# Ordering around the lead-in PSUM reductions, the output tail's row buffers and the final store wait in a sparse-adjacency attention kernel

A Trainium2 kernel in raw Bass, reviewed for correctness before it was run.

## The reference

~~~python
import numpy as np
import jax
import jax.numpy as jnp
def _softmax(x, axis=-1):
    return jax.nn.softmax(x, axis=axis)
def _gelu(x):
    return jax.nn.gelu(x, approximate=True)
def _silu(x):
    return jax.nn.silu(x)
def _sigmoid(x):
    return jax.nn.sigmoid(x)
def _layernorm(x, axis=-1, eps=1e-05):
    m = jnp.mean(x, axis=axis, keepdims=True)
    v = jnp.var(x, axis=axis, keepdims=True)
    return (x - m) / jnp.sqrt(v + eps)
def _scatter_add(tgt, idx, src, axis=0):
    return tgt.at[idx].add(src)
def _segment_sum(src, seg, n):
    return jax.ops.segment_sum(src, seg, n)
kernel_name = 'mk_adj_resnorm_d1_adj_r2_ecdd06'
def setup_inputs(seed: int=0):
    np.random.seed(seed)
    _w = jnp.asarray
    def _rec_inputs():
        import jax
        import jax.numpy as jnp
        _gk = jax.random.key(seed)
        x = 7.22e-05 + 1 * jax.random.normal(jax.random.fold_in(_gk, 1), (4096, 512), jnp.float32)
        _w = (1.0 + jnp.arange(4096, dtype=jnp.float32)) ** (-0.5)
        _w = _w / _w.mean()
        _pij = jnp.clip(0.000488281 * _w[:, None] * _w[None, :], 0.0, 1.0)
        _a = jax.random.uniform(jax.random.fold_in(_gk, 2), (4096, 4096)) < _pij
        _af = _a.astype(jnp.float32)
        adj = _af
        return (x, adj)
    x, adj = _rec_inputs()
    def _L0_gnn_setup():
        import jax, jax.numpy as jnp
        import numpy as np
        N = 4096
        D = 512
        key = jax.random.key(seed)
        ks = jax.random.split(key, 13)
        w_scale = 1.0 / np.sqrt(D)
        inp = {'query': jax.random.normal(ks[0], (N, D), dtype=jnp.float32), 'key': jax.random.normal(ks[1], (N, D), dtype=jnp.float32), 'value': jax.random.normal(ks[2], (N, D), dtype=jnp.float32), 'adj_matrix': jax.random.randint(ks[3], (N, N), 0, 2).astype(jnp.float32), 'Wq': jax.random.normal(ks[4], (D, D), dtype=jnp.float32) * w_scale, 'bq': jax.random.normal(ks[5], (D,), dtype=jnp.float32) * 0.01, 'Wk': jax.random.normal(ks[6], (D, D), dtype=jnp.float32) * w_scale, 'bk': jax.random.normal(ks[7], (D,), dtype=jnp.float32) * 0.01, 'Wv': jax.random.normal(ks[8], (D, D), dtype=jnp.float32) * w_scale, 'bv': jax.random.normal(ks[9], (D,), dtype=jnp.float32) * 0.01, 'Wm': jax.random.normal(ks[10], (D, D), dtype=jnp.float32) * w_scale, 'bm': jax.random.normal(ks[11], (D,), dtype=jnp.float32) * 0.01}
        return inp
    _L0_gnn_all = _L0_gnn_setup()
    _L0_gnn_in = {k: v for k, v in _L0_gnn_all.items() if k in ('key', 'value', 'Wq', 'bq', 'Wk', 'bk', 'Wv', 'bv', 'Wm', 'bm')}
    del _L0_gnn_all
    return {'x': x, 'adj': adj, 'L0_gnn_key': _L0_gnn_in['key'], 'L0_gnn_value': _L0_gnn_in['value'], 'L0_gnn_Wq': _L0_gnn_in['Wq'], 'L0_gnn_bq': _L0_gnn_in['bq'], 'L0_gnn_Wk': _L0_gnn_in['Wk'], 'L0_gnn_bk': _L0_gnn_in['bk'], 'L0_gnn_Wv': _L0_gnn_in['Wv'], 'L0_gnn_bv': _L0_gnn_in['bv'], 'L0_gnn_Wm': _L0_gnn_in['Wm'], 'L0_gnn_bm': _L0_gnn_in['bm']}
def reference(x, adj, L0_gnn_key, L0_gnn_value, L0_gnn_Wq, L0_gnn_bq, L0_gnn_Wk, L0_gnn_bk, L0_gnn_Wv, L0_gnn_bv, L0_gnn_Wm, L0_gnn_bm):
    import jax
    import jax.numpy as jnp
    def _L0_gnn_ref(query, key, value, adj_matrix, Wq, bq, Wk, bk, Wv, bv, Wm, bm):
        import jax, jax.numpy as jnp
        import numpy as np
        N = 4096
        D = 512
        q = query @ Wq.T + bq
        k = key @ Wk.T + bk
        v = value @ Wv.T + bv
        scale = q.shape[0] ** 0.5
        scores = jnp.einsum('nd,md->nm', q, k) / scale
        adj_scores = scores * adj_matrix
        adj_scores = jnp.where(jnp.abs(adj_scores) < 1e-05, -1000000000.0, adj_scores)
        prob = jax.nn.softmax(adj_scores, axis=-1)
        x = jnp.einsum('nm,md->nd', prob, v)
        return x @ Wm.T + bm
    x = _layernorm(x + _L0_gnn_ref(x, L0_gnn_key, L0_gnn_value, adj, L0_gnn_Wq, L0_gnn_bq, L0_gnn_Wk, L0_gnn_bk, L0_gnn_Wv, L0_gnn_bv, L0_gnn_Wm, L0_gnn_bm), axis=-1)
    return x
_drawn_inputs = setup_inputs
def setup_inputs(seed=0):
    import zlib
    import numpy as np
    out = dict(_drawn_inputs(seed))
    spreads = {}
    factors = {'L0_gnn_bq': 61.364, 'L0_gnn_bk': 64.0, 'L0_gnn_bv': 6.99, 'L0_gnn_bm': 6.509}
    for name, (base, spread) in spreads.items():
        noise = np.random.default_rng([zlib.crc32(name.encode()), seed]).standard_normal(out[name].shape)
        drawn = base * np.exp(spread * noise) if base else spread * noise
        out[name] = jnp.asarray(drawn.astype(out[name].dtype))
    for name, factor in factors.items():
        out[name] = (out[name] * factor).astype(out[name].dtype)
    return out
~~~

## The kernel before

This version failed with a data race:

~~~text
PsumBankConflict: PSUM bank conflict (core 0): PE WRITE(bank2) and the earlier Activation READ(bank2) both use PSUM bank 2, partitions 0-31, and nothing orders them: the earlier instruction is Activation instruction #40 and engine PE is only synchronized with Activation instructions through #39. Two engines may not access one 2048-byte PSUM bank within the same 32-partition quadrant at the same time, reads included and whether or not their bytes overlap (here partitions 0-127 on Activation and 0-127 on PE): the bank is one single-ported RAM per partition and the hardware does not arbitrate. On trn2 the NEFF runs to completion and NRT reports TRAINIUM_NC_ERROR_TYPE_PSUM_COLLISION (NRT_EXEC_COMPLETED_WITH_ERR, code 1004), a colliding read can return corrupted data and a colliding Activation or DVE write is mostly dropped; measured for every pairing of a PE write, an Activation read or write and a DVE read or write in one block, clean across quadrants and across banks. Order the two with a semaphore wait, or put them on different banks. (neuron-cc's scheduler fences such pairs, in a pass concourse does not run; Tile serializes the accesses to each PSUM bank.)
Prior Instruction I-3476 : ACT Activation out=[dt.float32@qT_set:R[Activation_tmp_3474][[16384, 128], [1, 512]]] in=[dt.float32@bank2_set:[[512, 128], [1, 512]], dt.float32@kv_set+7298:[[9216, 128], [1, 1]], 1, 0] func=ActivationFunctionType.Identity  update:S[q_sb]++1
[cut]
~~~

~~~python
from contextlib import ExitStack, contextmanager
import concourse.bass as bass
from concourse import mybir
F32 = mybir.dt.float32
BF16 = mybir.dt.bfloat16
I32 = mybir.dt.int32
ALU = mybir.AluOpType
ACT = mybir.ActivationFunctionType
AX_X = mybir.AxisListType.X
P = 128
N = 4096
D = 512
DC = D // P
T = N // P
HT = T // 2
G8 = P // HT
GK = N // G8
CH = 3
SLOTS = CH * P
GS = SLOTS // G8
SPC = P // G8
MAXR = -(-GK // GS)
NB = N // 512
HALVES = 2 * T
KV = 3
INV_SCALE = 1.0 / float(N) ** 0.5
MASKED = -1e9
TINY = 1e-5
C_ID = 0
C_DESC = C_ID + P
C_GRP = C_DESC + GK
C_SEL = C_GRP + P
C_BK = C_SEL + HT
C_BA = C_BK + 1
C_THR = C_BA + T
C_NEG = C_THR + MAXR
C_EPS = C_NEG + 1
C_B = C_EPS + 1
C_ALL = C_B + 3 * DC
@contextmanager
def strided(eng, start, stop, step):
    with eng.Fori(0, (stop - start) // step) as m:
        yield m * step + start
def build(nc, adj_tiles, adj_cols, kv_rows, value, x, xT, wq, wk, wv, wmT, bm, consts, out):
    with ExitStack() as ctx:
        def sb(name, shape, dt=F32):
            return ctx.enter_context(nc.sbuf_tensor(name, shape, dt))
        def sem(name):
            return ctx.enter_context(nc.semaphore(name))
        bank = [ctx.enter_context(nc.psum_tensor(f"bank{i}", [P, 512], F32)) for i in range(8)]
        cst = sb("cst", [P, C_ALL])
        ident = cst[:, C_ID:C_ID + P]
        descending = cst[:, C_DESC:C_DESC + GK]
        group_mask = cst[:, C_GRP:C_GRP + P].rearrange("p (g s) -> p g s", g=G8)
        tile_select = cst[:, C_SEL:C_SEL + HT]
        qT = sb("qT", [P, DC, N])
        G = sb("G", [P, DC, D])
        beta = sb("beta", [P, D])
        vsum = sb("vsum", [P, D])
        ones = sb("ones", [P, P])
        left = sb("left", [P, 2, GK])
        c_cols = sb("c_cols", [P, T])
        c_rows = sb("c_rows", [P, P])
        slots = sb("slots", [P, 2, GS])
        index = sb("index", [P, T, 2 * CH], I32)
        neg_max = sb("neg_max", [P, T])
        denom = sb("denom", [P, T])
        small = sb("small", [P, 64])
        rounds_i = sb("rounds_i", [1, 1], I32)
        O = sb("O", [P, T, D])
        o_flat = O[:, :, :].rearrange("p t d -> p (t d)")
        adj_buf = [o_flat[:, i * 2048:(i + 1) * 2048] for i in range(4)]
        joined = [o_flat[:, 8192 + i * 1024:8192 + (i + 1) * 1024].bitcast(BF16) for i in range(2)]
        xT_buf = [o_flat[:, 10240 + i * 2048:10240 + (i + 1) * 2048].rearrange("p (d n) -> p d n", d=DC)
                  for i in range(2)]
        v_buf = [o_flat[:, 14336 + i * 1024:14336 + (i + 1) * 1024] for i in range(2)]
        kv = sb("kv", [P, KV, CH, 2 * D])
        kv_flat = kv[:, :, :, :].rearrange("p b c d -> p (b c d)")
        w_left = kv_flat[:, 0:2048].rearrange("p (e d) -> p e d", e=DC)
        w_right = kv_flat[:, 2048:4096].rearrange("p (e d) -> p e d", e=DC)
        M = kv_flat[:, 4096:6144].rearrange("p (a d) -> p a d", a=DC)
        v_acc = kv_flat[:, 6144:7168]
        one_hot = kv_flat[:, 7168:7168 + 128].bitcast(BF16)
        u_col = kv_flat[:, 7296:7300]
        w_col = kv_flat[:, 7300:7304]
        kappa = kv_flat[:, 7304:7305]
        beta_row = kv_flat[0:1, 7344:7344 + D]
        bm_row = kv_flat[0:1, 7856:7856 + D]
        adj_g = sb("adj_g", [P, KV, CH, P])
        keyT = sb("keyT", [P, CH, D])
        zero_row = keyT[:, 2, :]
        prodT = sb("prodT", [P, 2, SLOTS])
        score = sb("score", [P, SLOTS])
        prob = sb("prob", [P, SLOTS])
        is_tiny = prob
        probT = sb("probT", [P, 2, SLOTS])
        c_diag = sb("c_diag", [P, 2, P])
        index_now = sb("index_now", [P, KV, 2 * CH], I32)
        chunk_max = sb("chunk_max", [P, 2])
        new_max = sb("new_max", [P, 2])
        alpha = sb("alpha", [P, 2])
        p_rest = sb("p_rest", [P, 2])
        p_sum = sb("p_sum", [P, 2])
        l_add = sb("l_add", [P, 2])
        spread = [prodT[:, i, 0:P].rearrange("p (g s) -> p g s", g=G8) for i in range(2)]
        x_buf = [kv_flat[:, i * 512:(i + 1) * 512] for i in range(4)]
        on_buf = [kv_flat[:, 3072 + i * 512:3072 + (i + 1) * 512] for i in range(2)]
        onT_buf = [kv_flat[:, 4096 + i * 512:4096 + (i + 1) * 512].rearrange("p (a r) -> p a r", a=DC)
                   for i in range(2)]
        y_buf = [kv_flat[:, 5120 + i * 512:5120 + (i + 1) * 512] for i in range(2)]
        fin_buf = [kv_flat[:, 6144 + i * 512:6144 + (i + 1) * 512] for i in range(2)]
        stats = kv_flat[:, 7168:7180].rearrange("p (b s) -> p b s", b=2)
        mean_var = kv_flat[:, 7184:7188].rearrange("p (b s) -> p b s", b=2)
        std = kv_flat[:, 7192:7194]
        rstd = kv_flat[:, 7200:7202]
        p_all = small[:, 0:T]
        r_denom = denom
        cst_in = sem("cst_in")
        passed = sem("passed")
        weights_in = sem("weights_in")
        weights2_in = sem("weights2_in")
        bm_in = sem("bm_in")
        filled = sem("filled")
        prep_ps = sem("prep_ps")
        prep_sb = sem("prep_sb")
        adj_in = [sem(f"adj_in{i}") for i in range(4)]
        xT_in = [sem(f"xT_in{i}") for i in range(2)]
        v_in = [sem(f"v_in{i}") for i in range(2)]
        v_added = sem("v_added")
        joined_sb = sem("joined_sb")
        joined_used = sem("joined_used")
        q_ps = sem("q_ps")
        q_sb = sem("q_sb")
        c_ps = sem("c_ps")
        c_sb = sem("c_sb")
        left_sb = sem("left_sb")
        lead_sb = sem("lead_sb")
        lead_ps = sem("lead_ps")
        kv_zeroed = sem("kv_zeroed")
        o_zeroed = sem("o_zeroed")
        rounds_ready = sem("rounds_ready")
        took = sem("took")
        spread_sb = sem("spread_sb")
        spread_ps = sem("spread_ps")
        index_ready = sem("index_ready")
        index_copied = sem("index_copied")
        gathered = [sem(f"gathered{i}") for i in range(KV)]
        keyT_ps = sem("keyT_ps")
        keyT_sb = sem("keyT_sb")
        c_ready = sem("c_ready")
        score_ps = sem("score_ps")
        prodT_sb = sem("prodT_sb")
        prod_ps = sem("prod_ps")
        abs_sb = sem("abs_sb")
        tiny_sb = sem("tiny_sb")
        masked = sem("masked")
        max_sb = sem("max_sb")
        new_max_sb = sem("new_max_sb")
        exp_sb = sem("exp_sb")
        weight_sb = sem("weight_sb")
        sum_sb = sem("sum_sb")
        state_sb = sem("state_sb")
        probT_ps = sem("probT_ps")
        probT_sb = sem("probT_sb")
        pv_ps = sem("pv_ps")
        o_sb = sem("o_sb")
        rest_sb = sem("rest_sb")
        end_sb = sem("end_sb")
        end_exp = sem("end_exp")
        end_l = sem("end_l")
        x_in = [sem(f"x_in{i}") for i in range(4)]
        xb_sb = sem("xb_sb")
        on_sb = sem("on_sb")
        onT_ps = sem("onT_ps")
        onT_sb = sem("onT_sb")
        y_ps = sem("y_ps")
        y_sb = sem("y_sb")
        stats_sb = sem("stats_sb")
        mean_sb = sem("mean_sb")
        std_sb = sem("std_sb")
        rstd_sb = sem("rstd_sb")
        fin_sb = sem("fin_sb")
        stored = [sem(f"stored{i}") for i in range(2)]
        FILLS = 9
        TAKES = 4 * GS // 8
        x_tiles = x.rearrange("(r t) d -> t r d", t=T)
        out_tiles = out.rearrange("(r t) d -> t r d", t=T)
        v_rows = value.rearrange("(b p k) d -> b p (k d)", p=P, k=2)
        def one(ap, i):
            return ap[bass.ds(i, 1)].rearrange("a p n -> p (a n)")
        def cols(ap, start, n):
            return ap[:, bass.ds(start, n)]
        def wait_apart(eng, s, value):
            eng.wait_ge(s, value)
            eng.sem_inc(passed, 1)
        def tile_steps(eng, step):
            step(0, 0, 0, True, False, False)
            step(1, 0, 1, True, True, False)
            with eng.Fori(0, (T - 2) // 6) as m:
                for j in range(6):
                    step(m * 6 + (2 + j), m * 2 + (2 + j) // KV, 2 + j, True, True, True)
            step(T, T // KV, T % 6, False, True, True)
            step(T + 1, (T + 1) // KV, (T + 1) % 6, False, False, True)
        def super_rounds(eng):
            eng.wait_ge(rounds_ready, 1)
            n = eng.value_load(rounds_i[0:1, 0:1], min_val=1, max_val=MAXR)
            return eng.Fori(0, n)
        IN_BUF = [len(range(b, T, KV)) for b in range(KV)]
        block = ctx.enter_context(nc.Block())
        @block.sync
        def _(sp):
            sp.dma_start(cst[:, :], consts).then_inc(cst_in, 16)
            sp.dma_start(w_left, wq.rearrange("(e p) d -> p e d", p=P)).then_inc(weights_in, 16)
            sp.dma_start(w_right, wk.rearrange("(e p) d -> p e d", p=P)).then_inc(weights_in, 16)
            sp.dma_start(bm_row, bm).then_inc(bm_in, 16)
            with strided(sp, 0, NB, 2) as nb:
                for j in range(2):
                    sp.wait_ge(c_ps, nb + (j + 1))
                    sp.dma_start(xT_buf[j], xT[bass.ds(nb + j, 1)].rearrange("a p d n -> p (a d) n")
                                 ).then_inc(xT_in[j], 16)
                    for i in range(2):
                        sp.wait_ge(v_added, nb * 2 + (2 * j + i + 1))
                        sp.dma_start(v_buf[i], one(v_rows, nb * 2 + (2 * j + i))).then_inc(v_in[i], 16)
                    for i in range(8):
                        sp.wait_ge(joined_sb, nb * 8 + (8 * j + i + 1))
                        sp.dma_start(adj_buf[i % 4], one(adj_tiles, nb * 8 + (8 * j + i))
                                     ).then_inc(adj_in[i % 4], 16)
            sp.wait_ge(end_sb, 1)
            for i in range(4):
                sp.dma_start(x_buf[i], x_tiles[i]).then_inc(x_in[i], 16)
            def store(t, s):
                sp.wait_ge(fin_sb, t + 1)
                sp.dma_start(one(out_tiles, t), fin_buf[s % 2]).then_inc(stored[s % 2], 16)
            with strided(sp, 0, T - 4, 4) as t:
                for j in range(4):
                    store(t + j, j)
                    sp.dma_start(x_buf[j], one(x_tiles, t + (j + 4))).then_inc(x_in[j], 16)
            for t in range(T - 4, T):
                store(t, t)
            for i in range(2):
                sp.wait_ge(stored[i], 16 * (T // 2))
        @block.gpsimd
        def _(pool):
            nc.gpsimd.memset(v_acc, 0.0).then_inc(v_added, 2)
            with strided(pool, 0, 2 * NB, 2) as b:
                for j in range(2):
                    pool.wait_ge(v_in[j], b * 8 + 16)
                    pool.wait_ge(v_added, b + (j + 2))
                    nc.gpsimd.tensor_tensor(v_acc, v_acc, v_buf[j], ALU.add).then_inc(v_added, 1)
            pool.wait_ge(lead_ps, 1)
            pool.wait_ge(c_sb, NB + 2)
            pool.wait_ge(joined_sb, HALVES + 4)
            nc.gpsimd.memset(kv_flat, 0.0).then_inc(kv_zeroed, 1)
            nc.gpsimd.memset(O[:, 0:HT, :], 0.0).then_inc(o_zeroed, 1)
            with super_rounds(pool) as r:
                wait_apart(pool, index_ready, r * (2 * CH) + 2 * CH)
                pool.wait_ge(kv_zeroed, 1)
                def gather(t, b, wait):
                    if wait:
                        wait_apart(pool, pv_ps, r * T + (t - (KV - 1)))
                    nc.gpsimd.tensor_copy(index_now[:, b, :], index[:, bass.ds(t, 1), :].rearrange("p a c -> p (a c)")
                                          ).then_inc(index_copied, 1)
                    wait_apart(pool, index_copied, r * T + (t + 1))
                    for c in range(CH):
                        pool.indirect_dma_start(
                            adj_g[:, b, c, :], None, adj_cols,
                            bass.IndirectOffsetOnAxis(index_now[:, b, CH + c:CH + c + 1], 0),
                        ).then_inc(gathered[b], 16)
                        pool.indirect_dma_start(
                            kv[:, b, c, :], None, kv_rows,
                            bass.IndirectOffsetOnAxis(index_now[:, b, c:c + 1], 0),
                            bounds_check=N - 1, oob_is_err=False,
                        ).then_inc(gathered[b], 16)
                for t in range(KV + 2):
                    gather(t, t % KV, t >= KV)
                with strided(pool, KV + 2, T, KV) as t:
                    for j in range(KV):
                        gather(t + j, (KV + 2 + j) % KV, True)
            pool.wait_ge(end_sb, 1)
            with strided(pool, 0, T, 4) as t:
                for j in range(4):
                    pool.wait_ge(x_in[j], t * 4 + 16)
                    nc.gpsimd.tensor_tensor(x_buf[j], x_buf[j], beta[:, :], ALU.add).then_inc(xb_sb, 1)
        @block.tensor
        def _(pe):
            pe.sem_inc(joined_used, 2)
            pe.sem_inc(c_ps, 2)
            pe.wait_ge(cst_in, 16)
            pe.wait_ge(filled, FILLS)
            pe.wait_ge(weights_in, 32)
            for a in range(DC):
                for e in range(DC):
                    mm = nc.tensor.matmul(bank[4 + a][:, :], w_left[:, e, a * P:(a + 1) * P], w_right[:, e, :],
                                          start=(e == 0), stop=(e == DC - 1))
                mm.then_inc(prep_ps, 1)
            bias = [cst[:, C_B + i * DC:C_B + (i + 1) * DC] for i in range(3)]
            for n, (w, b) in enumerate(((w_right, 0), (w_left, 1))):
                for a in range(DC):
                    for e in range(DC):
                        mm = nc.tensor.matmul(bank[2][:, n * DC + a:n * DC + a + 1], w[:, e, a * P:(a + 1) * P],
                                              bias[b][:, e:e + 1], start=(e == 0), stop=(e == DC - 1))
                mm.then_inc(prep_ps, 1)
            nc.tensor.matmul(bank[3][:, 0:DC], ones[:, :], small[:, 0:DC], start=True, stop=True
                             ).then_inc(prep_ps, 1)
            pe.wait_ge(weights2_in, 32)
            pe.wait_ge(prep_sb, DC + 3)
            for a in range(DC):
                for e in range(DC):
                    mm = nc.tensor.matmul(bank[4 + a][:, :], w_left[:, e, a * P:(a + 1) * P], w_right[:, e, :],
                                          start=(e == 0), stop=(e == DC - 1))
                mm.then_inc(prep_ps, 1)
            for e in range(DC):
                mm = nc.tensor.matmul(bank[2][0:1, :], bias[2][:, e:e + 1], w_right[:, e, :],
                                      start=(e == 0), stop=(e == DC - 1))
            mm.then_inc(prep_ps, 1)
            pe.wait_ge(prep_sb, 2 * DC + 4)
            nc.tensor.matmul(bank[3][:, :], ones[0:1, :], beta_row, start=True, stop=True).then_inc(prep_ps, 1)
            pe.wait_ge(prep_sb, 2 * DC + 5)
            for h in range(2):
                nc.tensor.matmul(bank[h][:, 0:P], one_hot[:, P:2 * P], one_hot[:, P:2 * P], start=True, stop=False,
                                 skip_group_check=True)
                with strided(pe, h * NB // 2, (h + 1) * NB // 2, 2) as nb:
                    for j in range(2):
                        pe.wait_ge(xT_in[j], nb * 8 + 16)
                        for a in range(DC):
                            pe.wait_ge(q_sb, nb * DC + (DC * j + a + 1))
                            for d in range(DC):
                                mm = nc.tensor.matmul(bank[2 + a % 2][:, :], M[:, d, a * P:(a + 1) * P],
                                                      xT_buf[j][:, d, :], start=(d == 0), stop=(d == DC - 1))
                            mm.then_inc(q_ps, 1)
                            for hh in range(2):
                                k = 2 * (DC * j + a) + hh
                                wait_apart(pe, joined_sb, nb * 8 + (k + 5))
                                for gg in range(G8 // 2):
                                    m = (DC * j + a) * G8 + hh * (G8 // 2) + gg
                                    at = (127 - m + h * (NB // 2) * DC * G8) - nb * (DC * G8)
                                    mm = nc.tensor.matmul(bank[h][:, :], cols(one_hot, at, P),
                                                          joined[hh][:, gg * GK:(gg + 1) * GK],
                                                          start=False, stop=False, skip_group_check=True)
                                mm.then_inc(joined_used, 1)
                        pe.wait_ge(c_sb, nb + (j + 1))
                        for k in range(4):
                            for d in range(DC):
                                mm = nc.tensor.matmul(bank[4 + j][:, k:k + 1],
                                                      xT_buf[j][:, d, k * P:(k + 1) * P], w_col[:, d:d + 1],
                                                      start=(d == 0), stop=(d == DC - 1))
                        mm.then_inc(c_ps, 1)
            pe.wait_ge(v_added, 2 + 2 * NB)
            for k in range(2):
                mm = nc.tensor.matmul(bank[2][:, :], ones[:, :], v_acc[:, k * D:(k + 1) * D],
                                      start=(k == 0), stop=(k == 1))
            mm.then_inc(lead_ps, 1)
            pe.wait_ge(c_sb, NB + 2)
            nc.tensor.transpose(bank[3][0:T, 0:P], c_cols[:, :], ident).then_inc(lead_ps, 1)
            pe.wait_ge(lead_sb, 5)
            nc.tensor.matmul(bank[4][0:1, 0:P], small[:, 42:43], ident, start=True, stop=True).then_inc(lead_ps, 1)
            with super_rounds(pe) as r:
                for k in range(2 * CH):
                    pe.wait_ge(spread_sb, r * (2 * CH) + (k + 1))
                    mm = nc.tensor.matmul(bank[5][:, k * HT:(k + 1) * HT],
                                          spread[k % 2].rearrange("p g s -> p (g s)"), tile_select,
                                          start=True, stop=True)
                    mm.then_inc(spread_ps, 1)
                wait_apart(pe, index_ready, r * (2 * CH) + 2 * CH)
                def step(t, third, s, new, mid, old):
                    n, p = r * T + t, s % 2
                    def keys(c):
                        if not (s < 1 and c < 2):
                            pe.wait_ge(keyT_sb, n * CH + (c - 1))
                        ps = bank[4 + (s * CH + c) % 2]
                        for a in range(DC):
                            mm = nc.tensor.transpose(ps[:, a * P:(a + 1) * P], kv[:, s % KV, c, a * P:(a + 1) * P],
                                                     ident)
                        mm.then_inc(keyT_ps, 1)
                    def scores(c):
                        pe.wait_ge(keyT_sb, n * CH + (c + 1))
                        ps = bank[6 + p][:, c * P:(c + 1) * P]
                        for a in range(DC):
                            nc.tensor.matmul(ps, keyT[:, c, a * P:(a + 1) * P], cols(qT[:, a, :], t * P, P),
                                             start=(a == 0), stop=False)
                        return nc.tensor.matmul(ps, ones[:, :], c_diag[:, p, :], start=False, stop=True)
                    if new:
                        pe.wait_ge(gathered[s % KV], (r * IN_BUF[s % KV] + (third + 1)) * (32 * CH))
                        keys(0)
                        keys(1)
                    if old:
                        pe.wait_ge(probT_sb, n - 1)
                        if s >= 4:
                            pe.wait_ge(o_sb, n - 3)
                        for c in range(CH):
                            mm = nc.tensor.matmul(bank[2 + p][:, :], probT[:, p, c * P:(c + 1) * P],
                                                  kv[:, (s - 2) % KV, c, D:2 * D], start=(c == 0), stop=(c == CH - 1))
                        mm.then_inc(pv_ps, 1)
                    if mid:
                        pe.wait_ge(prodT_sb, n)
                        if s >= 2:
                            pe.wait_ge(masked, n - 1)
                        for c in range(CH):
                            mm = nc.tensor.transpose(bank[0][:, c * P:(c + 1) * P],
                                                     prodT[:, 1 - p, c * P:(c + 1) * P], ident)
                        mm.then_inc(prod_ps, 1)
                    if new:
                        pe.wait_ge(c_ready, n + 1)
                        if s >= 2:
                            pe.wait_ge(prodT_sb, n - 1)
                        scores(0)
                        keys(2)
                        scores(1)
                        scores(2).then_inc(score_ps, 1)
                    if mid:
                        pe.wait_ge(weight_sb, n)
                        if s >= 2:
                            pe.wait_ge(probT_sb, n - 1)
                        for c in range(CH):
                            mm = nc.tensor.transpose(bank[1][:, c * P:(c + 1) * P], prob[:, c * P:(c + 1) * P], ident)
                        mm.then_inc(probT_ps, 1)
                tile_steps(pe, step)
            def out_step(t, s, new, old):
                if new:
                    pe.wait_ge(on_sb, t + 1)
                    if s >= 2:
                        pe.wait_ge(onT_sb, t - 1)
                    for a in range(DC):
                        mm = nc.tensor.transpose(bank[4 + s % 2][:, a * P:(a + 1) * P],
                                                 on_buf[s % 2][:, a * P:(a + 1) * P], ident)
                    mm.then_inc(onT_ps, 1)
                if old:
                    pe.wait_ge(onT_sb, t)
                    if s >= 3:
                        pe.wait_ge(y_sb, t - 2)
                    for a in range(DC):
                        mm = nc.tensor.matmul(bank[6 + s % 2][:, :], onT_buf[(s - 1) % 2][:, a, :], G[:, a, :],
                                              start=(a == 0), stop=(a == DC - 1))
                    mm.then_inc(y_ps, 1)
            for t in range(4):
                out_step(t, t, True, t >= 1)
            with strided(pe, 4, T, 4) as t:
                for j in range(4):
                    out_step(t + j, 4 + j, True, True)
            out_step(T, 4, False, True)
        @block.scalar
        def _(act):
            act.sem_inc(q_sb, 2)
            act.sem_inc(c_sb, 2)
            act.wait_ge(prep_ps, DC + 2)
            act.dma_start(w_left, wv.rearrange("(e p) d -> p e d", p=P)).then_inc(weights2_in, 16)
            act.dma_start(w_right, wmT.rearrange("(e p) d -> p e d", p=P)).then_inc(weights2_in, 16)
            act.wait_ge(prep_sb, DC + 3)
            with strided(act, 0, NB, 2) as nb:
                for j in range(2):
                    for a in range(DC):
                        act.wait_ge(q_ps, nb * DC + (DC * j + a + 1))
                        nc.scalar.activation(cols(qT[:, a, :], nb * 512 + 512 * j, 512), bank[2 + a % 2][:, :],
                                             ACT.Identity, bias=u_col[:, a:a + 1]).then_inc(q_sb, 1)
                    act.wait_ge(c_ps, nb + (j + 3))
                    nc.scalar.activation(cols(c_cols, nb * 4 + 4 * j, 4), bank[4 + j][:, 0:4],
                                         ACT.Identity, bias=kappa).then_inc(c_sb, 1)
            act.wait_ge(lead_ps, 1)
            with act.Fori(HT, T) as t:
                nc.scalar.activation(O[:, bass.ds(t, 1), :].rearrange("p a d -> p (a d)"), zero_row, ACT.Copy
                                     ).then_inc(o_zeroed, 1)
            with super_rounds(act) as r:
                act.wait_ge(index_ready, r * (2 * CH) + 2 * CH)
                def size_of_scores(n):
                    act.wait_ge(prod_ps, n)
                    nc.scalar.activation(is_tiny[:, :], bank[0][:, 0:SLOTS], ACT.Abs).then_inc(abs_sb, 1)
                def step(t, third, s, new, mid, old):
                    n, p = r * T + t, s % 2
                    if new:
                        for c in range(CH):
                            act.wait_ge(keyT_ps, n * CH + (c + 1))
                            if s >= 1:
                                act.wait_ge(score_ps, n)
                            nc.scalar.activation(keyT[:, c, :], bank[4 + (s * CH + c) % 2][:, :], ACT.Copy
                                                 ).then_inc(keyT_sb, 1)
                            if mid and c == 1:
                                size_of_scores(n)
                    if mid:
                        if not new:
                            size_of_scores(n)
                        q = 1 - p
                        act.wait_ge(new_max_sb, n)
                        nc.scalar.activation(alpha[:, q:q + 1], cols(neg_max, t - 1, 1), ACT.Exp,
                                             bias=new_max[:, q:q + 1], scale=-1.0).then_inc(exp_sb, 1)
                        nc.scalar.activation(p_rest[:, q:q + 1], cst[:, C_NEG:C_NEG + 1], ACT.Exp,
                                             bias=new_max[:, q:q + 1]).then_inc(exp_sb, 1)
                        nc.scalar.activation(prob[:, :], score[:, :], ACT.Exp, bias=new_max[:, q:q + 1],
                                             accum_out=p_sum[:, q:q + 1]).then_inc(exp_sb, 1)
                        act.wait_ge(probT_ps, n)
                        if s >= 3:
                            act.wait_ge(pv_ps, n - 2)
                        nc.scalar.activation(probT[:, q, :], bank[1][:, 0:SLOTS], ACT.Copy).then_inc(probT_sb, 1)
                tile_steps(act, step)
            act.wait_ge(rest_sb, 1)
            nc.scalar.activation(p_all, neg_max[:, :], ACT.Exp, bias=cst[:, C_NEG:C_NEG + 1]).then_inc(end_exp, 1)
            def out_step(t, s, new, old):
                if new:
                    act.wait_ge(onT_ps, t + 1)
                    if s >= 2:
                        act.wait_ge(y_ps, t - 1)
                    nc.scalar.activation(onT_buf[s % 2].rearrange("p a r -> p (a r)"), bank[4 + s % 2][:, :], ACT.Copy
                                         ).then_inc(onT_sb, 1)
                if old:
                    act.wait_ge(mean_sb, t - 1)
                    nc.scalar.activation(std[:, s % 2:s % 2 + 1], mean_var[:, s % 2, 1:2], ACT.Sqrt,
                                         bias=cst[:, C_EPS:C_EPS + 1]).then_inc(std_sb, 1)
            for t in range(4):
                out_step(t, t, True, t >= 2)
            with strided(act, 4, T, 4) as t:
                for j in range(4):
                    out_step(t + j, 4 + j, True, True)
            out_step(T, 4, False, True)
            out_step(T + 1, 5, False, True)
        @block.vector
        def _(dve):
            dve.sem_inc(joined_sb, 4)
            dve.sem_inc(stored[0], 16)
            dve.sem_inc(stored[1], 16)
            nc.vector.memset(ones[:, :], 1.0).then_inc(filled, 1)
            nc.vector.memset(zero_row, 0.0).then_inc(filled, 1)
            nc.vector.memset(c_rows[:, :], 0.0).then_inc(filled, 1)
            nc.vector.memset(neg_max[:, :], -MASKED).then_inc(filled, 1)
            nc.vector.memset(denom[:, :], 0.0).then_inc(filled, 1)
            nc.vector.memset(one_hot, 0.0).then_inc(filled, 1)
            nc.vector.memset(kappa, 0.0).then_inc(filled, 1)
            dve.wait_ge(filled, 7)
            nc.vector.memset(one_hot[:, 127:128], 1.0).then_inc(filled, 1)
            dve.wait_ge(cst_in, 16)
            nc.vector.tensor_tensor(small[:, 0:DC], cst[:, C_B:C_B + DC], cst[:, C_B + DC:C_B + 2 * DC], ALU.mult
                                    ).then_inc(filled, 1)
            for a in range(DC):
                dve.wait_ge(prep_ps, a + 1)
                nc.vector.tensor_scalar(M[:, a, :], bank[4 + a][:, :], INV_SCALE, None, ALU.mult).then_inc(prep_sb, 1)
            dve.wait_ge(prep_ps, DC + 2)
            nc.vector.tensor_scalar(u_col, bank[2][:, 0:DC], INV_SCALE, None, ALU.mult).then_inc(prep_sb, 1)
            nc.vector.tensor_scalar(w_col, bank[2][:, DC:2 * DC], INV_SCALE, None, ALU.mult).then_inc(prep_sb, 1)
            dve.wait_ge(prep_ps, DC + 3)
            nc.vector.tensor_scalar(small[:, 8:8 + DC], bank[3][:, 0:DC], INV_SCALE, 0.0, ALU.mult, ALU.add,
                                    accum_out=kappa).then_inc(prep_sb, 1)
            for a in range(DC):
                dve.wait_ge(prep_ps, DC + 4 + a)
                nc.vector.tensor_copy(G[:, a, :], bank[4 + a][:, :]).then_inc(prep_sb, 1)
            dve.wait_ge(prep_ps, 2 * DC + 4)
            dve.wait_ge(bm_in, 16)
            nc.vector.tensor_tensor(beta_row, bank[2][0:1, :], bm_row, ALU.add).then_inc(prep_sb, 1)
            dve.wait_ge(prep_ps, 2 * DC + 5)
            nc.vector.tensor_copy(beta[:, :], bank[3][:, :]).then_inc(prep_sb, 1)
            with dve.Fori(0, HALVES // 4) as k:
                for i in range(4):
                    dve.wait_ge(adj_in[i], k * 16 + 16)
                    dve.wait_ge(joined_used, k * 4 + (i + 1))
                    nc.vector.tensor_scalar(joined[i % 2], adj_buf[i], 0.0, None, ALU.not_equal
                                            ).then_inc(joined_sb, 1)
            dve.wait_ge(joined_used, HALVES + 2)
            for h in range(2):
                nc.vector.scalar_tensor_tensor(left[:, h, :], bank[h][:, :], 0.0, descending, ALU.is_gt, ALU.mult
                                               ).then_inc(lead_sb, 1)
            dve.wait_ge(lead_sb, 2)
            for h in range(2):
                nc.vector.tensor_scalar(keyT[:, h, :], left[:, h, :], 0.0, 0.0, ALU.is_gt, ALU.add,
                                        accum_out=small[:, 40 + h:41 + h]).then_inc(lead_sb, 1)
            dve.wait_ge(lead_sb, 4)
            nc.vector.tensor_tensor(small[:, 42:43], small[:, 40:41], small[:, 41:42], ALU.max).then_inc(lead_sb, 1)
            dve.wait_ge(lead_ps, 1)
            nc.vector.tensor_copy(vsum[:, :], bank[2][:, :]).then_inc(lead_sb, 1)
            dve.wait_ge(lead_ps, 2)
            nc.vector.tensor_copy(c_rows[0:T, :], bank[3][0:T, 0:P]).then_inc(lead_sb, 1)
            dve.wait_ge(lead_ps, 3)
            nc.vector.tensor_reduce(small[0:1, 43:44], bank[4][0:1, 0:P], AX_X, ALU.max).then_inc(lead_sb, 1)
            dve.wait_ge(lead_sb, 8)
            nc.vector.tensor_scalar(small[0:1, 44:44 + MAXR], cst[0:1, C_THR:C_THR + MAXR], small[0:1, 43:44], 0.0,
                                    ALU.is_lt, ALU.add, accum_out=small[0:1, 60:61]).then_inc(lead_sb, 1)
            dve.wait_ge(lead_sb, 9)
            nc.vector.tensor_copy(rounds_i[:, :], small[0:1, 60:61]).then_inc(rounds_ready, 1)
            with super_rounds(dve) as r:
                k = 0
                for h in range(2):
                    for i in range(0, GS, 8):
                        if k:
                            wait_apart(dve, took, r * TAKES + k)
                        nc.vector.max(slots[:, h, i:i + 8], left[:, h, :]).then_inc(took, 1)
                        wait_apart(dve, took, r * TAKES + (k + 1))
                        nc.vector.match_replace(left[:, h, :], slots[:, h, i:i + 8], left[:, h, :], 0.0
                                                ).then_inc(took, 1)
                        k += 2
                for c in range(CH):
                    for h in range(2):
                        k = 2 * c + h
                        if k >= 2:
                            dve.wait_ge(spread_ps, r * (2 * CH) + (k - 1))
                        nc.vector.tensor_tensor(spread[k % 2], group_mask,
                                                slots[:, h, c * SPC:(c + 1) * SPC].unsqueeze(1)
                                                .broadcast_to([P, G8, SPC]), ALU.mult).then_inc(spread_sb, 1)
                dve.wait_ge(spread_ps, r * (2 * CH) + 2 * CH)
                for c in range(CH):
                    v = bank[5][:, c * T:(c + 1) * T]
                    nc.vector.tensor_scalar(index[:, :, c], v, -float(G8), cst[:, C_BK:C_BK + 1], ALU.mult, ALU.add
                                            ).then_inc(index_ready, 1)
                    nc.vector.scalar_tensor_tensor(index[:, :, CH + c], v, -float(G8 * T), cst[:, C_BA:C_BA + T],
                                                   ALU.mult, ALU.add).then_inc(index_ready, 1)
                dve.wait_ge(o_zeroed, 1 + HT)
                def step(t, third, s, new, mid, old):
                    n, p = r * T + t, s % 2
                    if new:
                        nc.vector.tensor_scalar(c_diag[:, p, :], c_rows[:, :], cols(ident, t, 1), None, ALU.mult
                                                ).then_inc(c_ready, 1)
                    if old:
                        dve.wait_ge(pv_ps, n - 1)
                        acc = O[:, bass.ds(t - 2, 1), :].rearrange("p a d -> p (a d)")
                        nc.vector.scalar_tensor_tensor(acc, acc, alpha[:, p:p + 1], bank[2 + p][:, :],
                                                       ALU.mult, ALU.add).then_inc(o_sb, 1)
                    if mid:
                        q = 1 - p
                        dve.wait_ge(prod_ps, n)
                        prod = bank[0][:, 0:SLOTS]
                        dve.wait_ge(abs_sb, n)
                        nc.vector.tensor_scalar(is_tiny[:, :], is_tiny[:, :], TINY, MASKED, ALU.is_lt, ALU.mult
                                                ).then_inc(tiny_sb, 1)
                        dve.wait_ge(tiny_sb, n)
                        nc.vector.tensor_tensor(score[:, :], is_tiny[:, :], prod, ALU.add).then_inc(masked, 1)
                        dve.wait_ge(masked, n)
                        nc.vector.tensor_reduce(chunk_max[:, q:q + 1], score[:, :], AX_X, ALU.max, negate=True
                                                ).then_inc(max_sb, 1)
                        dve.wait_ge(max_sb, n)
                        nc.vector.tensor_tensor(new_max[:, q:q + 1], chunk_max[:, q:q + 1], cols(neg_max, t - 1, 1),
                                                ALU.min).then_inc(new_max_sb, 1)
                        dve.wait_ge(exp_sb, n * 3)
                        nc.vector.tensor_scalar(prob[:, :], prob[:, :], p_rest[:, q:q + 1], None, ALU.subtract
                                                ).then_inc(weight_sb, 1)
                        nc.vector.scalar_tensor_tensor(l_add[:, q:q + 1], p_rest[:, q:q + 1], -float(SLOTS),
                                                       p_sum[:, q:q + 1], ALU.mult, ALU.add).then_inc(sum_sb, 1)
                        dve.wait_ge(sum_sb, n)
                        l = cols(denom, t - 1, 1)
                        nc.vector.scalar_tensor_tensor(l, l, alpha[:, q:q + 1], l_add[:, q:q + 1],
                                                       ALU.mult, ALU.add).then_inc(state_sb, 1)
                        nc.vector.tensor_copy(cols(neg_max, t - 1, 1), new_max[:, q:q + 1]).then_inc(state_sb, 1)
                    if new:
                        dve.wait_ge(score_ps, n + 1)
                        nc.vector.tensor_tensor(prodT[:, p, :], bank[6 + p][:, 0:SLOTS],
                                                adj_g[:, s % KV, :, :].rearrange("p c r -> p (c r)"), ALU.mult
                                                ).then_inc(prodT_sb, 1)
                tile_steps(dve, step)
                dve.wait_ge(o_sb, r * T + T)
                dve.wait_ge(state_sb, r * (2 * T) + 2 * T)
            dve.sem_inc(rest_sb, 1)
            dve.sem_inc(end_sb, 1)
            dve.wait_ge(end_exp, 1)
            nc.vector.scalar_tensor_tensor(denom[:, :], p_all, float(N), denom[:, :], ALU.mult, ALU.add
                                           ).then_inc(end_l, 1)
            dve.wait_ge(end_l, 1)
            nc.vector.reciprocal(r_denom[:, :], denom[:, :]).then_inc(end_l, 1)
            dve.wait_ge(end_l, 2)
            def out_step(t, s, new, mid, old):
                if new:
                    if s >= 2:
                        dve.wait_ge(onT_ps, t - 1)
                    nc.vector.scalar_tensor_tensor(on_buf[s % 2], vsum[:, :], cols(p_all, t, 1),
                                                   O[:, bass.ds(t, 1), :].rearrange("p a d -> p (a d)"),
                                                   ALU.mult, ALU.add).then_inc(on_sb, 1)
                if mid:
                    b = s % 2
                    dve.wait_ge(y_ps, t - 1)
                    dve.wait_ge(xb_sb, t - 1)
                    nc.vector.scalar_tensor_tensor(y_buf[b], bank[6 + (s + 1) % 2][:, :], cols(r_denom, t - 2, 1),
                                                   x_buf[(s - 2) % 4], ALU.mult, ALU.add).then_inc(y_sb, 1)
                    dve.wait_ge(y_sb, t - 1)
                    nc.vector.bn_stats(stats[:, b, :], y_buf[b]).then_inc(stats_sb, 1)
                    wait_apart(dve, stats_sb, t - 1)
                    nc.vector.bn_aggr(mean_var[:, b, :], stats[:, b, :]).then_inc(mean_sb, 1)
                if old:
                    b = (s - 3) % 2
                    dve.wait_ge(std_sb, t - 2)
                    nc.vector.reciprocal(rstd[:, b:b + 1], std[:, b:b + 1]).then_inc(rstd_sb, 1)
                    dve.wait_ge(rstd_sb, t - 2)
                    dve.wait_ge(stored[b], (t - s) * 8 + (16 * ((s - 3) // 2) + 16))
                    nc.vector.tensor_scalar(fin_buf[b], y_buf[b], mean_var[:, b, 0:1], rstd[:, b:b + 1],
                                            ALU.subtract, ALU.mult).then_inc(fin_sb, 1)
            for t in range(4):
                out_step(t, t, True, t >= 2, t >= 3)
            with strided(dve, 4, T, 4) as t:
                for j in range(4):
                    out_step(t + j, 4 + j, True, True, True)
            for t in range(T, T + 3):
                out_step(t, t, False, t < T + 2, True)
def layout(adj, key, value, x, Wq, Wk, Wv, Wm, bq, bk, bv, bm):
    import numpy as np
    a = adj.reshape(P, T, GK, 2, G8 // 2)
    const = np.zeros((P, C_ALL), np.float32)
    p = np.arange(P)
    const[:, C_ID:C_ID + P] = np.eye(P)
    const[:, C_DESC:C_DESC + GK] = GK - np.arange(GK)
    const[:, C_GRP:C_GRP + P] = (p % G8)[:, None] == (p // SPC)[None, :]
    const[:, C_SEL:C_SEL + HT] = (p // G8)[:, None] == np.arange(HT)[None, :]
    const[:, C_BK] = N + p // SPC
    const[:, C_BA:C_BA + T] = (T * (N + p // SPC))[:, None] + np.arange(T)[None, :]
    const[:, C_THR:C_THR + MAXR] = np.array([-1] + [GS * q for q in range(1, MAXR)])
    const[:, C_NEG] = MASKED
    const[:, C_EPS] = 1e-5
    for i, b in enumerate((bq, bk, bv)):
        const[:, C_B + i * DC:C_B + (i + 1) * DC] = b.reshape(DC, P).T
    return {
        "adj_tiles": np.ascontiguousarray(a.transpose(1, 3, 0, 4, 2)).reshape(HALVES, P, N // 2),
        "adj_cols": np.concatenate([adj.reshape(P, T, N).transpose(2, 1, 0).reshape(N * T, P),
                                    np.zeros((G8 * T, P), adj.dtype)]),
        "kv_rows": np.concatenate([key, value], axis=1),
        "value": value,
        "x": x,
        "xT": np.ascontiguousarray(x.reshape(P, NB, T // NB, DC, P).transpose(1, 4, 3, 2, 0)).reshape(NB, P, DC, 512),
        "wq": Wq, "wk": Wk, "wv": Wv, "wmT": np.ascontiguousarray(Wm.T),
        "bm": bm.reshape(1, D),
        "consts": const,
    }
def kernel(x, adj, L0_gnn_key, L0_gnn_value, L0_gnn_Wq, L0_gnn_bq, L0_gnn_Wk, L0_gnn_bk, L0_gnn_Wv, L0_gnn_bv,
           L0_gnn_Wm, L0_gnn_bm):
    import numpy as np
    import concourse.bacc as bacc
    from concourse.bass_utils import run_bass_kernel_spmd
    given = [np.asarray(i) for i in (adj, L0_gnn_key, L0_gnn_value, x, L0_gnn_Wq, L0_gnn_Wk, L0_gnn_Wv, L0_gnn_Wm,
                                     L0_gnn_bq, L0_gnn_bk, L0_gnn_bv, L0_gnn_bm)]
    arrays = layout(*given)
    nc = bacc.Bacc("TRN2", target_bir_lowering=False, num_devices=1)
    args = {n: nc.dram_tensor(n, a.shape, mybir.dt.from_np(a.dtype), kind="ExternalInput").ap()
            for n, a in arrays.items()}
    out = nc.dram_tensor("out", (N, D), F32, kind="ExternalOutput").ap()
    build(nc, out=out, **args)
    r = run_bass_kernel_spmd(nc, [arrays], core_ids=[0])
    return r.results[0]["out"]
~~~

## The change

The kernel computes masked graph attention by picking, for each 128-row tile, only the columns that hold an edge, gathering their key and value rows, and running an online softmax before a residual layernorm. This revision makes TensorE wait for all of ScalarE's PSUM evacuations before it reuses banks 2 and 3 for the value sum and the transposed row constants. It makes VectorE wait for the earlier normalised row before refilling the same `y_buf`. It also makes the final wait count the 16 preset on each `stored` semaphore, so that the last stores have landed when the kernel ends.

~~~diff
--- before.py
+++ after.py
@@ -237,9 +237,9 @@
                     sp.dma_start(x_buf[j], one(x_tiles, t + (j + 4))).then_inc(x_in[j], 16)
             for t in range(T - 4, T):
                 store(t, t)
             for i in range(2):
-                sp.wait_ge(stored[i], 16 * (T // 2))
+                sp.wait_ge(stored[i], 16 * (T // 2) + 16)
         @block.gpsimd
         def _(pool):
             nc.gpsimd.memset(v_acc, 0.0).then_inc(v_added, 2)
             with strided(pool, 0, 2 * NB, 2) as b:
@@ -345,13 +345,13 @@
                                                       xT_buf[j][:, d, k * P:(k + 1) * P], w_col[:, d:d + 1],
                                                       start=(d == 0), stop=(d == DC - 1))
                         mm.then_inc(c_ps, 1)
             pe.wait_ge(v_added, 2 + 2 * NB)
+            pe.wait_ge(c_sb, NB + 2)
             for k in range(2):
                 mm = nc.tensor.matmul(bank[2][:, :], ones[:, :], v_acc[:, k * D:(k + 1) * D],
                                       start=(k == 0), stop=(k == 1))
             mm.then_inc(lead_ps, 1)
-            pe.wait_ge(c_sb, NB + 2)
             nc.tensor.transpose(bank[3][0:T, 0:P], c_cols[:, :], ident).then_inc(lead_ps, 1)
             pe.wait_ge(lead_sb, 5)
             nc.tensor.matmul(bank[4][0:1, 0:P], small[:, 42:43], ident, start=True, stop=True).then_inc(lead_ps, 1)
             with super_rounds(pe) as r:
@@ -660,8 +660,10 @@
                 if mid:
                     b = s % 2
                     dve.wait_ge(y_ps, t - 1)
                     dve.wait_ge(xb_sb, t - 1)
+                    if s >= 4:
+                        dve.wait_ge(fin_sb, t - 3)
                     nc.vector.scalar_tensor_tensor(y_buf[b], bank[6 + (s + 1) % 2][:, :], cols(r_denom, t - 2, 1),
                                                    x_buf[(s - 2) % 4], ALU.mult, ALU.add).then_inc(y_sb, 1)
                     dve.wait_ge(y_sb, t - 1)
                     nc.vector.bn_stats(stats[:, b, :], y_buf[b]).then_inc(stats_sb, 1)
~~~

## The check

The check is the build for the chip, then a run in the instruction-level simulator with its race detector on. The run must end, and the outputs must be finite and agree with the reference within bounds. The ways it can end:

A. it passes
B. a data race: two accesses to the same memory (SBUF, PSUM or DRAM) that nothing orders, a PSUM bank conflict among them
C. a semaphore race: a wait that different increments can meet, or an increment or clear that is not ordered with a wait and can change what the wait sees
D. deadlock or hang: instructions wait on each other for ever, whether the build finds the cycle, the simulator stops, or the run times out
E. NaN or inf turns up in an output or on the way
F. wrong values: finite, but they differ from the reference by more than the check allows
G. a read of memory that was never written or still holds another tile's data, or an access out of bounds
H. the build refuses the kernel: no space, an operand or instruction that the hardware rules do not allow, or a check of the builder such as low-precision accumulation
I. the chip stops the program with an error

## The review, before the run

**Reported bank.** The last `q_sb` wait on PE is 6·4+4+3+1 = 32. The preset is 2, so only 30 of the 32 evacuations were covered, and the 31st reads bank 2. `pe.wait_ge(c_sb, NB + 2)` now precedes the bank 2 matmul. It needs 2 + 8 = 10, and the last increment is a ScalarE instruction issued after every q evacuation. Banks 2, 3, 4 and 5 are all free of ScalarE reads at that point. No cycle forms, because ScalarE needs only `q_ps` and `c_ps`, which PE has already given.

**Stores.** `stored[i]` starts at 16 and gets 16 stores of 16, which makes 272 = `16 * (T // 2) + 16`. The `fin_buf` wait gives 16, 32, 32, 48 for s = 4..7 and advances 32 per four tiles, so one store per buffer is in flight. The preset is ordered before any store through `fin_sb`.

**y_buf.** Step t writes tile t-2 over tile t-4, whose `fin` ran in step t-1 and left `fin_sb` at t-3. The new wait asks for exactly t-3. At t = 2 and 3 both buffers are fresh. At t = 32 and 33 it asks 29 and 30, both reached. It also orders `rstd` and `mean_var` reuse. `stats` reuse is ordered through `mean_sb`, ScalarE and `std_sb`.

**Least trusted: the static `s` guards in the six-step loop.** Every later trip drops some waits again at s = 2 and 3.
- `if s >= 4: pe.wait_ge(o_sb, n - 3)` is missing at t = 8, 9, 14 and so on. PE waited for `weight_sb` of step t-1, which VectorE issues after the o update of step t-2. Banks 2 and 3 are safe.
- `if s >= 3: act.wait_ge(pv_ps, n - 2)` is missing at t = 8 and so on. `probT_ps` n is raised after PE's product for tile t-3, so `probT` is safe.

**Other PSUM banks in the loop.**
- Bank 0: ScalarE's `Abs` precedes VectorE through `abs_sb`; PE rewrites after `masked` n-1.
- Bank 1: PE rewrites after `probT_sb` n-1.
- Banks 4 and 5: chunk i waits for `keyT_sb` i-1. Bank 5's index reads precede `index_ready`, on which PE waits.
- Banks 6 and 7: guarded by `prodT_sb` n-1, and in the tail by `y_sb` t-2.

**SBUF reuse.**
- `kv_flat` and O are cleared only after `lead_ps` 1, `c_sb` 10 and `joined_sb` 68 on GpSimd. ScalarE's half of O follows `lead_ps` 1, by which time PE has observed the joined, x and value consumers.
- The `o_zeroed` wait is 1 + 16, the exact total.
- A gather into a reused buffer waits until tile t-3's product is done. That covers `kv`, `adj_g` and `index_now`.
- `gathered[b]` counts 96 per tile, with 11, 11 and 10 uses per round.
- `prob`, `score`, `alpha`, `new_max` and `p_sum` are each ordered by `exp_sb`, `new_max_sb` or `probT_ps`.

**A second round.** Slots are 48 per group, and mean load is about 30 to 36, so a second round is possible. VectorE waits for `o_sb` and `state_sb` totals before rebuilding indices, and GpSimd, TensorE and ScalarE wait for `index_ready`. The step number n uses r·T.

**Values.**
- A slot code v gives column N + g - 8v = 8k + g. Empty slots give N + g, which the bounds check skips. Their adjacency rows are the appended zeros.
- Skipped rows hold zeros or finite old data, so no NaN enters.
- Rows without edges give prob - p_rest = 0, denominator N and the plain value mean, as the reference does.
- The folding of Wq with Wk and Wv with Wm, the bias terms and the layernorm agree algebraically.

**Remaining doubt.** The stage after the old failure has no evidence of running. The preset on a DMA semaphore departs from the Trainium skill's DMA page, which wants such a semaphore at zero on first use. The arithmetic here is nevertheless consistent.

A 0.79, B 0.08, C 0.03, D 0.02, E 0.01, F 0.04, G 0.01, H 0.01, I 0.01

Forecast: A

## The result

The version passed the check.

## Why

**Bank 2, the place that failed before.** The failing pair was a PE write and an Activation read of bank 2. The read's bias is at `kv_set+7298`, which is `u_col` column 2, so it is an a = 2 evacuation.

PE's last `pe.wait_ge(q_sb, nb * DC + (DC * j + a + 1))` asks for 24 + 4 + 3 + 1 = 32. The preset is 2, so it covers 30 of the 32 evacuations. The 31st is a = 2 of the last block, and it reads bank 2. This fits the report that PE was "only synchronized with Activation instructions through #39".

`pe.wait_ge(c_sb, NB + 2)` now stands before the bank 2 matmul. It needs 10, a preset of 2 plus all eight constant evacuations. ScalarE issues the eighth after the last q evacuation, so both bank 2 and bank 3 are drained. Of the three edits only this move touches the reported pair, and the race is gone.

A wait for `NB + 1` would not have helped. The seventh constant evacuation follows only 28 q evacuations, fewer than PE already knew about. The wait closes no cycle either, since ScalarE's last need is `c_ps` 10, which PE has already raised.

**`y_buf` in the tail.** Step t writes tile t-2 over tile t-4. Tile t-4 is read by the `fin_buf` instruction of step t-1, which leaves `fin_sb` at t-3. `dve.wait_ge(fin_sb, t - 3)` asks for exactly that: 1 at t = 4, and 30 at t = 33. Asking for t-2 would hang, because that increment comes later in the same step on the same engine.

**The stores.** Each `stored[i]` starts at 16 and receives 16 stores of 16, so 272 is its final value. `sp.wait_ge(stored[i], 16 * (T // 2) + 16)` asks for 272. The old 256 was met one store early, and 288 would never be met. The wait before `fin_buf` is rewritten allows one store per buffer in flight, so no two stores mix their counts.

**Guards on the static `s` in the six-step loop.** They drop out again on later trips, and other waits cover them.
- At t = 8 and 9 the `o_sb` wait is absent. In step t-1, however, PE waited for `weight_sb`, which VectorE raises after the O update of step t-2.
- At t = 8 ScalarE's `pv_ps` wait is absent. Its `probT_ps` wait follows PE's product for tile t-3.

**Gathers.** Six DMAs of 16 give 96 per tile, and `(r * IN_BUF[s % KV] + (third + 1)) * (32 * CH)` asks for full multiples of 96. Within a round a buffer is refilled only after `pv_ps` shows that its old tile is consumed; the first three gathers of a later round rest on the `index_ready` wait instead.

**What is not settled.** The earlier run stopped at bank 2, so nothing shows whether the old `y_buf` order or the old final wait would have failed; not run. The run does not say how many super rounds the data needed, so the round boundary rests on reading the code. The margin of the outputs against the bounds is not shown.

## On a chip

The code presets DMA semaphores, as in `dve.sem_inc(stored[0], 16)`, while the Trainium skill's DMA page ("DMA: Bandwidth & Descriptors") asks that a DMA semaphore be 0 at its first DMA use. The simulator accepted the preset; nothing shown tells what the chip does with it. The accuracy of ScalarE's tabled Exp and Sqrt on silicon is also left open; that rests on the skill's ScalarE pages.

## The review in hindsight

The review was right. Its deciding step was to subtract the preset: "The preset is 2, so only 30 of the 32 evacuations were covered, and the 31st reads bank 2." It then showed that the moved `c_sb` wait needs the last ScalarE increment, which follows every q evacuation in program order. That explains the old failure and the cure with one count.

It also did the work that a repair of one reported race does not do by itself. It matched the values of the two tail edits exactly against the increments, and it asked which waits vanish at s = 2 and 3 on later loop trips, finding a substitute for each.

One figure is weaker than the rest: "mean load is about 30 to 36" was stated without a count. Nothing hangs on it, because the round boundary was checked for any number of rounds.

## What to carry to other kernels

When a semaphore is preset to let a pipeline start, subtract the preset from every later wait value before counting what that wait covers: a wait inside the loop that looks like "all done" can leave the last buffers uncovered. After such a loop, check that the first reuse of a PSUM bank is ordered after that bank's last access, for example by a wait for the full total, preset included, or for a later increment of the same engine. Where one wait is meant to cover all the earlier reads of an in-order engine, check that its last increment belongs to an engine instruction issued after all those reads, not to a sequencer-only instruction with no covering wait or drain before it. Work out a new wait value in both directions, since one too low can leave the access open and one too high may never be met.
